# A change to a kernel

A Trainium2 kernel in raw Bass. Each change is traced through the code before it is run; then its result is given, and at the end why.

## The inputs

From the reference program:

~~~python
kernel_name = 'mk_perceiver_d2_seqx_r8_8d0760'
~~~

The reference program's inputs, by name, type and shape:

~~~text
x: float32 [32, 64, 256]
ctx_512: float32 [32, 1601, 64]
L0_xattn_Wq: float32 [256, 256]
L0_xattn_Wkv_expand: float32 [512, 64]
L0_xattn_Wout: float32 [256, 256]
L0_attn_Wq: float32 [256, 256]
L0_attn_bq: float32 [256]
L0_attn_Wk: float32 [256, 256]
L0_attn_bk: float32 [256]
L0_attn_Wv: float32 [256, 256]
L0_attn_bv: float32 [256]
L0_attn_Wo: float32 [256, 256]
L0_attn_bo: float32 [256]
L0_ffn_w1: float32 [1024, 256]
L0_ffn_w2: float32 [256, 1024]
L1_xattn_Wq: float32 [2048, 256]
L1_xattn_w_kc_q: float32 [16, 128, 192]
L1_xattn_w_kc_kv: float32 [16, 128, 64]
L1_xattn_W_qr: float32 [16, 192, 64]
L1_xattn_W_kr: float32 [16, 64, 64]
L1_xattn_Wo: float32 [256, 2048]
L1_attn_Wq: float32 [256, 256]
L1_attn_Wk: float32 [256, 256]
L1_attn_Wv: float32 [256, 256]
L1_attn_Wo: float32 [256, 256]
L1_ffn_gate_w: float32 [16, 256]
L1_ffn_sgate_w: float32 [1, 256]
L1_ffn_w13: float32 [16, 352, 256]
L1_ffn_w2: float32 [16, 256, 176]
L1_ffn_shared_gate_up_w: float32 [1408, 256]
L1_ffn_shared_down_w: float32 [256, 704]
~~~

## The kernel

This version passes the check below. Parts that the changes do not touch are left out, as marked.

~~~python
import math
from contextlib import ExitStack
import numpy as np
import concourse.bass as bass
from concourse import mybir
F32 = mybir.dt.float32
F32R = mybir.dt.float32r
BF16 = mybir.dt.bfloat16
ALU = mybir.AluOpType
ACT = mybir.ActivationFunctionType
AX = mybir.AxisListType
P = 128
B, S, D = 32, 64, 256
# ... lines 14 to 28 left out
        self.engine, self.sem, self.base, self.n = engine, sem, 0, 0
# ... lines 30 to 39 left out
def rounds(engine, first, order, start=lambda r: None):
# ... lines 41 to 53 left out
def staggered(engine, first, body, start=lambda r: None):
# ... lines 55 to 69 left out
def small_attention(nc, sb, pb, sem, kind, name, w, x_all, const, nth, steps_before):
    ident, identb, maskb, head4, onesbd = (const[k] for k in ("ident", "identb", "maskb", "head4", "onesbd"))
    G = range(SLOTS)
    before = nth * NT
# ... lines 74 to 133 left out
    with nc.Block() as block:
# ... lines 135 to 155 left out
        def _(pe):
# ... lines 157 to 206 left out
            def scores(r, g):
# ... lines 208 to 212 left out
                for c in range(DC):
                    for u in range(2):
                        rows = slice(S * u, S * u + S)
                        for b in range(2):
                            last = pe.matmul(score[g][S * b:S * b + S, u, c * D:(c + 1) * D],
                                             qT[g][rows, c, b * S:(b + 1) * S], kbd[g][rows, c, :, b * S:(b + 1) * S],
# ... lines 219 to 311 left out
        def _(dve):
# ... lines 313 to 333 left out
            def turn(r, g):
# ... lines 335 to 362 left out
            if kind == "rope":
                staggered(dve, ((gather, 0), (gather, 1), (normalise, 0), (normalise, 1), (gather, 2), (normalise, 2),
                                (turn, 0), (turn, 1), (turn, 2), (gather, 3), (normalise, 3), (shift, 0)),
                          ((gather, 4), (shift, 1), (normalise, 4), (scale_heads, 0), (turn, 3), (update_x, 0)),
# ... lines 367 to 373 left out
CH, CK, CQ = 16, 128, 192
HALF = CQ // 2
CP = CH // 2
QW = CP * S
SKP = 1608
KQ = SKP // 4
NKT = -(-SK // P)
SKT = NKT * P
KROUNDS = 4
NSUM = NKT - 1
PIECES = 16
def context_weights(sb, prep_sb, a):
    kept = (sb("cx_wbig", [P, DC, CP, 2 * CQ]), sb("cx_mw", [P, CP, 2, 3, DCX]), sb("cx_wvo", [P, CP, D]))
    shapes = {"wq": [P, CH, D], "wkcq": [P, CH, CQ], "wqrT": [DCX, CH, 2, CQ], "wkrT": [DCX, CH, DCX],
              "wkckv": [P, CH, DCX], "woT": [P, CH, D]}
    raw = {key: prep_sb(f"cx_{key}", shape) for key, shape in shapes.items()}
    return kept, raw, [(raw[key][tuple(slice(None) for _ in shape)], a[f"cx_{key}"])
                       for key, shape in shapes.items()]
def absorb_weights(nc, sem, raw, wbig, mw, wvo):
    wq, wkcq, wqrT, wkrT, wkckv, woT = (raw[key] for key in ("wq", "wkcq", "wqrT", "wkrT", "wkckv", "woT"))
    with ExitStack() as prep:
        bank = [prep.enter_context(nc.psum_tensor(f"cx_prep{i}", [P, 512], F32)) for i in range(8)]
        s_made = sem("cx_prep_made")
        s_dve = sem("cx_prep_kept_dve")
        s_act = sem("cx_prep_kept_act")
        def big(pe, o, n):
            j, c = divmod(n, DC)
            for e in range(2):
                last = pe.matmul(o[:, e * CQ:(e + 1) * CQ], wq[:, 2 * j + e, c * P:(c + 1) * P],
                                 wkcq[:, 2 * j + e, :], start=True, stop=True)
            return last
        def rotated(pe, o, j):
            for cs in range(2):
                for e, tile, rows, cols in ((0, 0, slice(0, P), slice(0, P)), (0, 1, slice(0, 64), slice(P, CQ)),
                                            (1, 1, slice(64, P), slice(P, CQ)), (1, 2, slice(0, P), slice(0, P))):
                    at = (cs * 3 + tile) * DCX
                    last = pe.matmul(o[rows, at:at + DCX], wqrT[:, 2 * j + e, cs, cols], wkrT[:, 2 * j + e, :],
                                     start=True, stop=True)
            return last
        def values(pe, o, j):
            for e in range(2):
                last = pe.matmul(o[DCX * e:DCX * e + DCX, 0:D], wkckv[:, 2 * j + e, :], woT[:, 2 * j + e, :],
                                 start=True, stop=True)
            return last
        jobs = [(big, n, wbig[:, n % DC, n // DC, :], 2 * CQ) for n in range(CP * DC)]
        jobs += [(rotated, j, mw[:, j, :, :, :], 6 * DCX) for j in range(CP)]
        jobs += [(values, j, wvo[:, j, :], D) for j in range(CP)]
        with nc.Block() as block:
            @block.tensor
            def _(pe):
                for n, (product, j, _, _) in enumerate(jobs):
                    if n >= 8:
                        pe.wait_ge(s_act if n % 2 else s_dve, (n - 8) // 2 + 1)
                    product(pe, bank[n % 8], j).then_inc(s_made, 1)
            @block.vector
            def _(dve):
                for n, (_, _, kept, w) in enumerate(jobs):
                    if n % 2 == 0:
                        dve.wait_ge(s_made, n + 1)
                        dve.tensor_copy(kept, bank[n % 8][:, 0:w]).then_inc(s_dve, 1)
            @block.scalar
            def _(act):
                for n, (_, _, kept, w) in enumerate(jobs):
                    if n % 2 == 1:
                        act.wait_ge(s_made, n + 1)
                        act.copy(kept, bank[n % 8][:, 0:w]).then_inc(s_act, 1)
def context_attention(nc, sb, pb, sem, a, x_all, const, wbig, mw, wvo):
    ident = const["ident"]
    tab = sb("cx_tab", [P, 2, 3, S])
    kcos = sb("cx_kcos", [P, NKT, DCX])
    ksin = sb("cx_ksin", [P, NKT, DCX])
    ctx = sb("cx_ctx", [P, NKT, DCX])
    ctxr = sb("cx_ctxr", [P, NKT, DCX])
    kr = sb("cx_kr", [P, NKT, DCX])
    khl = sb("cx_khl", [P, NKT, 2, DCX])
    kp = [sb(f"cx_kp{i}", [P, SKT], F32R) for i in range(2)]
    k1 = [sb(f"cx_k1{i}", [P, SKP], F32R) for i in range(2)]
    k2 = [sb(f"cx_k2{i}", [P, SKP], F32R) for i in range(2)]
    kv = [sb(f"cx_kv{i}", [P, NKT, DCX]) for i in range(2)]
    q1 = [sb(f"cx_q1{i}", [P, 2, CP, S], F32R) for i in range(2)]
    q2 = [sb(f"cx_q2{i}", [P, 2, CP, S], F32R) for i in range(2)]
    qs = sb("cx_qs", [DCX, 2, CP, S])
    stats = sb("cx_stats", [P, 6])
    mv = sb("cx_mv", [P, 3])
# ... lines 458 to 464 stand in the diff
    ones = sb("cx_ones", [P, DCX])
    identb = sb("cx_identb", [P, P], BF16)
    mhalf = sb("cx_mhalf", [P, PIECES // 2, 2])
    nmax = sb("cx_nmax", [P, PIECES // 2])
    nmh = sb("cx_nmh", [P, PIECES // 2], BF16)
    nml = sb("cx_nml", [P, PIECES // 2], BF16)
    summed = sb("cx_summed", [P, CP, S])
    heads = sb("cx_heads", [P, CP, 2, S])
    mx = [pb(f"cx_mx{i}", [P, 2, 512]) for i in range(2)]
    st = [pb(f"cx_st{e}", [P, 512]) for e in range(2)]
    av = pb("cx_av", [P, 512])
    misc = pb("cx_misc", [P, 512])
    load(nc, sem("cx_loaded"), [(tab[:, :, :, :], a["cx_tab"]), (kcos[:, :, :], a["cx_kcos"]),
                                (ksin[:, :, :], a["cx_ksin"])])
    s_set = sem("cx_padding_set")
    s_one = sem("cx_ones_set")
    s_ctx = sem("cx_context_loaded")
    s_rope = sem("cx_context_turned")
    s_kr = sem("cx_keys_summed")
    s_kh = sem("cx_kh_kept")
    s_kl = sem("cx_kl_kept")
    s_kt = sem("cx_keys_transposed")
    s_kp = sem("cx_turned_keys_kept")
    s_kd = [sem("cx_even_keys_moved"), sem("cx_odd_keys_moved")]
    s_kv = sem("cx_kv_kept")
    s_var = sem("cx_variance")
    s_rstd = sem("cx_rstd_made")
    s_xn = sem("cx_normalised")
    s_xT = sem("cx_x_turned")
    s_xTc = sem("cx_xT_kept")
    s_big = sem("cx_big_queries")
    s_rot = sem("cx_queries_rotated")
    s_eff = sem("cx_queries_made")
    s_q1a = sem("cx_even_q1_kept")
    s_q2a = sem("cx_even_q2_kept")
    s_q1b = sem("cx_odd_q1_kept")
    s_q2b = sem("cx_odd_q2_kept")
    s_mx = sem("cx_max_scores")
    s_mr = sem("cx_max_reduced")
    s_nm = sem("cx_negated_max")
    s_row = sem("cx_max_row")
    s_rowk = sem("cx_max_row_kept")
    s_st = sem("cx_scores")
    s_exp = sem("cx_exp")
    s_av = sem("cx_values_added")
    s_acc = sem("cx_exp_sum")
    s_sum = sem("cx_denominators")
    s_rcp = sem("cx_reciprocals")
    s_avk = sem("cx_summed_kept")
    s_hd = sem("cx_heads_scaled")
    s_out = sem("cx_out")
    s_x = sem("cx_x_updated")
    s_dve = sem("cx_dve_step")
    def nk(kt):
        return min(P, SK - kt * P)
    HEADS_AT = 2
    OUT_AT = 5
    SUM_AT = 4
    KH_AT = 6
    KL_AT = 7
    TURN_AT = 7
    QUERIES_AT = 7
    NORM_AT = 10
    NEGATE_AT = 9
    ROWS_AT = 11
    def pieces(e, kt, third):
        start, end = (9, 3 * NEGATE_AT + 3) if e else (4, 3 * QUERIES_AT)
        first = lambda k: min(max(0, -(-(k - start) * PIECES // (end - start))), PIECES)
        return range(first(3 * kt + third), first(3 * kt + third + 1))
    def slot(kt):
        return kt % RING if kt < NKT - 1 else RING
    def batches(engine, before, batch):
        before()
        batch(0, 0, 0, True, True, True)
        with engine.Fori(0, NT - 2) as t:
            batch(2 * t + 1, t, 1, True, True, True)
            batch(2 * t + 2, t + 1, 0, True, True, True)
        batch(B - 3, NT - 2, 1, True, True, False)
        batch(B - 2, NT - 1, 0, False, True, False)
        batch(B - 1, NT - 1, 1, False, False, False)
    def is_first(n):
        return isinstance(n, int) and n == 0
    with nc.Block() as block:
        @block.sync
        def _(sp):
# ... lines 550 to 566 left out
            def batch(n, t, e, more, next, far):
# ... lines 568 to 574 left out
        def _(pool):
# ... lines 576 to 584 left out
                    pool.wait_ge(s_kv, n)
                pool.tensor_tensor(kr[:, :, :], ctx[:, :, :], ctxr[:, :, :], ALU.add).then_inc(s_kr, 1)
            def keep_kl(n):
                pool.wait_ge(s_kh, n + 1)
                pool.tensor_tensor(khl[:, :, 1, :], kr[:, :, :], khl[:, :, 0, :], ALU.subtract).then_inc(s_kl, 1)
            def root(t):
                pool.wait_ge(s_var, t + 1)
                pool.tensor_tensor(rstd[:, :], mv[:, 1:2], const["minus_half"][:, 0:1], ALU.pow).then_inc(s_rstd, 1)
            def add(n, kt):
                rows = slice(0, nk(kt))
                pool.wait_ge(s_exp, n * 2 * NKT + 2 * kt + 2)
                if kt == 1:
                    pool.wait_ge(s_sum, n)
                else:
                    pool.wait_ge(s_acc, n * NSUM + kt - 1)
                sofar = prob[0][rows, :, :] if kt == 1 else acc[rows, :, :]
                pool.tensor_tensor(acc[rows, :, :], sofar, prob[slot(kt)][rows, :, :], ALU.add).then_inc(s_acc, 1)
            def before():
                for i in range(2):
                    pool.memset(k2[i][DCX:P, :].bitcast(F32), 0.0).then_inc(s_set, 1)
                    pool.memset(q2[i][DCX:P, :, :, :].bitcast(F32), 0.0).then_inc(s_set, 1)
                pool.wait_ge(s_set, 4)
                for i in range(2):
                    pool.memset(k2[i][DCX:DCX + 1, :].bitcast(F32), 1.0).then_inc(s_set, 1)
                pool.wait_ge(s_set, 6)
                root(0)
                for n in range(2):
                    rotate(n, 0)
                    rotate(n, 1)
                    sum_keys(n)
                    keep_kl(n)
                root(1)
                rotate(2, 0)
                rotate(2, 1)
            def batch(n, t, e, more, next, far):
                for kt in range(1, NKT):
                    add(n, kt)
                    if kt == NORM_AT and far and e == 1:
                        root(t + 2)
                    if kt in (NORM_AT - 1, NORM_AT + 1) and far:
                        rotate(n + 3, kt // NORM_AT)
                    if kt == SUM_AT and more:
                        sum_keys(n + 2)
                    if kt == KL_AT and more:
                        keep_kl(n + 2)
            batches(pool, before, batch)
        @block.tensor
        def _(pe):
            def turn_keys(n, r):
                if r == 0:
                    pe.wait_ge(s_kl, n + 1)
                else:
                    pe.wait_ge(s_kp, KROUNDS * n + r)
                for kt in range(4 * r, min(4 * r + 4, NKT)):
                    last = pe.transpose(misc[:, kt % 4 * P:(kt % 4 + 1) * P], khl[:, kt, :, :], ident[:, :])
                last.then_inc(s_kt, 1)
            def turn_x(t):
                pe.wait_ge(s_xn, t + 1)
                if not is_first(t):
                    pe.wait_ge(s_mr, 2 * t * PIECES)
                for c in range(DC):
                    last = pe.transpose(mx[0][:, 0, c * P:(c + 1) * P], xn[:, c * P:(c + 1) * P], ident[:, :])
                last.then_inc(s_xT, 1)
            def big(t, j):
                if j == 0:
                    pe.wait_ge(s_xTc, t + 1)
                if j >= 2:
                    pe.wait_ge(s_rot, t * CP + j - 1)
                for tile in range(3):
                    for c in range(DC):
                        last = pe.matmul(mx[j % 2][:, 0, tile * P:(tile + 1) * P],
                                         wbig[:, c, j, tile * P:(tile + 1) * P], xnT[:, c, :],
                                         start=(c == 0), stop=(c == DC - 1))
                last.then_inc(s_big, 1)
            def effective(t, j):
                pe.wait_ge(s_rot, t * CP + j + 1)
                at = (j % 4) * P
                for cs in range(2):
                    for i in range(2):
                        for e in range(2):
# ... lines 665 to 678 stand in the diff
                    pe.wait_ge(s_kp, KROUNDS * (n + 1))
                    if e == 0:
                        pe.wait_ge(s_q1a, 2 * t + 2)
                        pe.wait_ge(s_q2a, 2 * t + 2)
                    else:
                        pe.wait_ge(s_q1b, t + 1)
                        pe.wait_ge(s_q2b, t + 1)
                if not (is_first(n) and i < 2):
                    pe.wait_ge(s_mr, n * PIECES + max(i - 1, 0))
                q = q1[e][:, :, :, :].rearrange("p e j s -> p (e j s)")[:, (i // 2) * P:(i // 2 + 1) * P]
                for h in range(2):
                    lo = (2 * b + h) * KQ
                    last = pe.matmul(mx[b][:, h, 0:KQ], q, kp[e][:, lo:lo + KQ], start=True, stop=True)
                last.then_inc(s_mx, 1)
            def max_rows(n, p):
                if p == 0:
                    pe.wait_ge(s_nm, n + 1)
                for i in range(4):
                    for part, (w, lo) in enumerate(((nmh, True), (nml, False))):
                        last = pe.matmul(mx[p][0:1, 0, i * P:(i + 1) * P], w[:, 4 * p + i:4 * p + i + 1], identb[:, :],
                                         start=(part == 0), stop=(part == 1))
                last.then_inc(s_row, 1)
            def scores(n, t, e, kt, p):
                keys = slice(kt * P, kt * P + nk(kt))
                g = 2 * kt + p
                if not (is_first(n) and g < 2):
                    pe.wait_ge(s_exp, n * 2 * NKT + g - 1)
                if g == 0:
                    pe.wait_ge(s_rowk, 2 * n + 2)
                    pe.wait_ge(s_kd[e], 32 * t + 32)
                pe.matmul(st[p][0:nk(kt), :], k1[e][:, keys], q1[e][:, p, :, :], start=True, stop=False)
                pe.matmul(st[p][0:nk(kt), :], k2[e][:, keys], q2[e][:, p, :, :], start=False, stop=True)\
                    .then_inc(s_st, 1)
            def values(n, e, kt):
                pe.wait_ge(s_exp, n * 2 * NKT + 2 * kt + 2)
                if kt == 0:
                    pe.wait_ge(s_kv, n + 1)
                    if not is_first(n):
                        pe.wait_ge(s_avk, n)
                for p in range(2):
                    last = pe.matmul(av[DCX * p:DCX * p + DCX, :], kv[e][0:nk(kt), kt, :],
                                     prob[slot(kt)][0:nk(kt), p, :], start=(kt == 0), stop=(kt == NKT - 1))
                last.then_inc(s_av, 1)
            def denominators(n):
                pe.wait_ge(s_acc, (n + 1) * NSUM)
                if isinstance(n, int) and n > 0:
                    pe.wait_ge(*((s_hd, n) if n % 2 else (s_x, n // 2)))
                pe.wait_ge(s_rowk, min(2 * n + 4, 2 * B) if isinstance(n, int) else 2 * n + 4)
                for p in range(2):
                    last = pe.matmul(misc[DCX * p:DCX * p + DCX, :], ones[:, :], acc[:, p, :], start=True, stop=True)
                last.then_inc(s_sum, 1)
            def out(t):
                pe.wait_ge(s_hd, 2 * t + 2)
                for j in range(CP):
                    last = pe.matmul(misc[:, 0:D], heads[:, j, :, :], wvo[:, j, :],
                                     start=(j == 0), stop=(j == CP - 1))
                last.then_inc(s_out, 1)
            def before():
                pe.wait_ge(s_set, 6)
                pe.wait_ge(s_one, 1)
                for r in range(KROUNDS):
# ... lines 740 to 746 stand in the diff
                    turn_keys(1, r)
                max_rows(0, 0)
                max_rows(0, 1)
                scores(0, 0, 0, 0, 0)
                scores(0, 0, 0, 0, 1)
# ... lines 752 to 765 stand in the diff
                            if kt == ROWS_AT and third == 1:
                                max_rows(n + 1, 0)
                                max_rows(n + 1, 1)
                    if kt == QUERIES_AT - 1 and more and e == 0:
                        turn_x(t + 1)
                    if kt == 0 and not is_first(n):
                        denominators(n - 1)
                    if kt == OUT_AT and e == 0 and not is_first(n):
                        out(t - 1)
                    if 0 <= kt - TURN_AT < KROUNDS and more:
                        if kt == TURN_AT and not is_first(n):
                            if e == 0:
                                pe.wait_ge(s_x, t)
                            else:
                                pe.wait_ge(s_hd, n)
                        turn_keys(n + 2, kt - TURN_AT)
            batches(pe, before, batch)
            denominators(B - 1)
            out(NT - 1)
        @block.scalar
        def _(act):
            def keep_kh(n):
                act.wait_ge(s_kr, n + 1)
                if not is_first(n):
                    act.wait_ge(s_kt, KROUNDS * n)
                act.copy(khl[:, :, 0, :].bitcast(F32R), kr[:, :, :]).then_inc(s_kh, 1)
            def keep_kv(n, e):
                act.wait_ge(s_kr, n + 1)
                if not isinstance(n, int) or n >= 2:
                    act.wait_ge(s_av, (n - 1) * NKT)
                act.copy(kv[e][:, :, :], kr[:, :, :]).then_inc(s_kv, 1)
            def keep_turned(n, t, e, r):
                act.wait_ge(s_kt, KROUNDS * n + r + 1)
                if r == 0 and (not isinstance(n, int) or n >= 2):
                    act.wait_ge(s_kd[e], 32 * t)
                w = P * (min(4 * r + 4, NKT) - 4 * r)
                act.copy(kp[e][:, 4 * r * P:4 * r * P + w], misc[:, 0:w]).then_inc(s_kp, 1)
            def keep_x(t):
                act.wait_ge(s_xT, t + 1)
                act.copy(xnT[:, :, :], mx[0][:, 0, 0:D]).then_inc(s_xTc, 1)
            def keep_queries(t, g):
                act.wait_ge(s_eff, t * CP + 4 * g + 4)
                if g == 0 and not is_first(t):
                    act.wait_ge(s_st, (2 * t - 1) * 2 * NKT)
                    act.wait_ge(s_q2b, t)
                for e in range(2):
                    q = mx[g][DCX * e:DCX * e + DCX, 1, :].rearrange("p (j b s) -> p j b s", b=2, s=S)
                    for up in range(2):
                        act.copy(q1[0][DCX * up:DCX * up + DCX, e, 4 * g:4 * g + 4, :], q[:, :, 0, :])
                    last = act.copy(qs[:, e, 4 * g:4 * g + 4, :], q[:, :, 1, :])
                last.then_inc(s_q1a, 1)
            def odd_queries(t):
                if not is_first(t):
                    act.wait_ge(s_st, 2 * t * 2 * NKT)
                for up in range(2):
                    last = act.copy(q1[1][DCX * up:DCX * up + DCX, :, :, :], qs[:, :, :, :])
                last.then_inc(s_q1b, 1)
            def exps(n, kt):
                rows = slice(0, nk(kt))
                for p in range(2):
                    act.wait_ge(s_st, n * 2 * NKT + 2 * kt + p + 1)
                    if p == 0 and not (is_first(n) and (kt < RING or kt == NKT - 1)):
                        if kt == NKT - 1:
                            use, m = n - 1, NKT - 1
                        elif kt < RING:
                            use, m = n - 1, NKT - 1 - RING + kt
                        else:
                            use, m = n, kt - RING
                        act.wait_ge(s_av, use * NKT + m + 1)
                        act.wait_ge(s_acc, use * NSUM + max(m, 1))
                    act.activation(prob[slot(kt)][rows, p, :], st[p][rows, :], ACT.Exp).then_inc(s_exp, 1)
            def keep_rows(n, e, p):
                act.wait_ge(s_row, 2 * n + p + 1)
                act.copy(q2[e][DCX:DCX + 1, p, :, :], mx[p][0:1, 0, :]).then_inc(s_rowk, 1)
            def keep_summed(n):
                act.wait_ge(s_av, (n + 1) * NKT)
                if not is_first(n):
                    act.wait_ge(s_hd, n)
                act.copy(summed[:, :, :], av[:, :]).then_inc(s_avk, 1)
            def before():
                act.wait_ge(s_set, 6)
                keep_kh(0)
                keep_kv(0, 0)
                for r in range(KROUNDS):
                    keep_turned(0, 0, 0, r)
                keep_x(0)
                for g in range(2):
                    keep_queries(0, g)
                keep_kh(1)
                for r in range(KROUNDS):
                    keep_turned(1, 0, 1, r)
                keep_rows(0, 0, 0)
                keep_rows(0, 0, 1)
            def batch(n, t, e, more, next, far):
                for kt in range(NKT):
                    exps(n, kt)
                    if kt == 0 and not is_first(n):
                        keep_summed(n - 1)
                    if kt == 0 and e == 0:
                        odd_queries(t)
                    if kt in (0, 1) and more and e == 1:
                        keep_queries(t + 1, kt)
                    if kt == 1 and next:
                        keep_kv(n + 1, 1 - e)
                    if kt == KH_AT and more:
                        keep_kh(n + 2)
                    if kt == QUERIES_AT and more and e == 0:
                        keep_x(t + 1)
                    if 0 <= kt - TURN_AT - 1 < KROUNDS and more:
                        keep_turned(n + 2, t + 1, e, kt - TURN_AT - 1)
                    if kt == ROWS_AT and next:
                        keep_rows(n + 1, 1 - e, 0)
                        keep_rows(n + 1, 1 - e, 1)
            batches(act, before, batch)
            keep_summed(B - 1)
        @block.vector
        def _(dve):
            step = Steps(dve, s_dve)
            def gather(t, base):
                step.start(base)
                x = x_all[:, bass.ds(t, 1), :]
                step.done(dve.bn_stats(stats[:, :], x))
                dve.memset(mv[:, 2:3], 0.0)
                step.done(dve.bn_aggr(mv[:, 0:2], stats[:, :]))
                dve.tensor_scalar(mv[:, 1:2], mv[:, 1:2], EPS, None, ALU.add).then_inc(s_var, 1)
            def normalise(t):
                x = x_all[:, bass.ds(t, 1), :]
                dve.wait_ge(s_rstd, t + 1)
                if not is_first(t):
                    dve.wait_ge(s_xT, t)
# ... lines 896 to 906 stand in the diff
                dve.wait_ge(s_q1a, 2 * t + g + 1)
                for e in range(2):
                    q = mx[g][DCX * e:DCX * e + DCX, 1, :].rearrange("p (j b s) -> p j b s", b=2, s=S)
                    last = dve.tensor_tensor(q2[0][0:DCX, e, 4 * g:4 * g + 4, :], q[:, :, 0, :],
                                             q1[0][0:DCX, e, 4 * g:4 * g + 4, :].bitcast(F32), ALU.subtract)
                last.then_inc(s_q2a, 1)
            def odd_queries(t):
                dve.wait_ge(s_q1b, t + 1)
                dve.tensor_tensor(q2[1][0:DCX, :, :, :], qs[:, :, :, :], q1[1][0:DCX, :, :, :].bitcast(F32),
                                  ALU.subtract).then_inc(s_q2b, 1)
            def reduce_max(n, i):
                dve.wait_ge(s_mx, n * PIECES + i + 1)
                dve.tensor_reduce(mhalf[:, i // 2, i % 2:i % 2 + 1], mx[i % 2][:, :, 0:KQ], AX.XY, ALU.max)\
                    .then_inc(s_mr, 1)
            def negate_max(n, base):
                step.start(base)
                dve.wait_ge(s_mr, (n + 1) * PIECES)
                step.done(dve.tensor_reduce(nmax[:, :], mhalf[:, :, :], AX.X, ALU.max, negate=True))
                step.done(dve.tensor_copy(nmh[:, :], nmax[:, :]))
                dve.tensor_tensor(nml[:, :], nmax[:, :], nmh[:, :], ALU.subtract).then_inc(s_nm, 1)
            def invert(n, half):
                dve.wait_ge(s_sum, n + 1)
                cols = slice(half * QW // 2, (half + 1) * QW // 2)
                dve.reciprocal(misc[:, cols], misc[:, cols]).then_inc(s_rcp, 1)
            def scale_heads(n, e):
                dve.wait_ge(s_rcp, 2 * n + 2)
                dve.wait_ge(s_avk, n + 1)
                dve.tensor_tensor(heads[:, :, e, :], summed[:, :, :], misc[:, :].rearrange("p (j s) -> p j s", s=S),
                                  ALU.mult).then_inc(s_hd, 1)
            def update_x(t):
                dve.wait_ge(s_out, t + 1)
                x = x_all[:, bass.ds(t, 1), :]
                dve.tensor_tensor(x, misc[:, 0:D].unsqueeze(1), x, ALU.add).then_inc(s_x, 1)
            def before():
                dve.memset(ones[:, :], 1.0)
                dve.tensor_copy(identb[:, :], ident[:, :]).then_inc(s_one, 1)
                gather(0, 0)
                normalise(0)
                for j in range(CP):
                    rotate(0, j)
                    if j == 5:
                        split(0, 0)
                split(0, 1)
                gather(1, 2)
                normalise(1)
                for i in range(PIECES):
                    reduce_max(0, i)
                negate_max(0, 4)
            def batch(n, t, e, more, next, far):
                base = 6 + 6 * t - (0 if more or e else 2)
                for kt in range(NKT):
                    for third in range(3):
                        if third < 2 and more and e == 0 and 0 <= kt - QUERIES_AT < CP // 2:
                            rotate(t + 1, 2 * (kt - QUERIES_AT) + third)
                        if next:
                            for i in pieces(e, kt, third):
                                reduce_max(n + 1, i)
                    if kt == 0 and e == 0:
                        odd_queries(t)
                    if kt in (1, 2) and more and e == 1:
                        split(t + 1, kt - 1)
                    if kt in (HEADS_AT, HEADS_AT + 1) and not is_first(n):
                        invert(n - 1, kt - HEADS_AT)
                        if kt == HEADS_AT + 1:
                            scale_heads(n - 1, 1 - e)
                    if kt == OUT_AT + 1 and e == 0 and not is_first(n):
                        update_x(t - 1)
                    if next and kt == NEGATE_AT:
                        negate_max(n + 1, base + 2 * e)
                    if kt == NORM_AT and far and e == 1:
                        gather(t + 2, base + 4)
                    if kt == NORM_AT + 2 and far and e == 1:
                        normalise(t + 2)
            batches(dve, before, batch)
            invert(B - 1, 0)
            invert(B - 1, 1)
            scale_heads(B - 1, 1)
            update_x(NT - 1)
def context_layout(inp, a, rows, spread):
    f = np.float32
# ... lines 987 to 1012 left out
def quantise_rows(dve, step, rows, q_out, amax, inv, back, tmp, signal):
    step.each(lambda g: dve.tensor_reduce(amax[g], rows[g], AX.X, ALU.max, apply_absolute_value=True))
# ... lines 1015 to 1019 left out
    step.each(lambda g: dve.tensor_scalar(tmp[g], rows[g], inv[g], ROUND, ALU.mult, ALU.add))
# ... lines 1021 to 1220 left out
    before = sb("moe_before", [P, E, E])
# ... lines 1222 to 1225 left out
def experts_mlp(nc, sb, pb, sem, x_all, const, wgu, wd, wr, before):
# ... lines 1227 to 1276 left out
    with nc.Block() as block:
# ... lines 1278 to 1289 left out
        def _(pe):
# ... lines 1291 to 1312 left out
            def turn(t, q):
# ... lines 1314 to 1332 left out
            def tile(t, g, follows):
                for e in range(NE):
                    gate_up(t, g, e)
                    if e in TURN:
                        turn(t, TURN[e])
# ... lines 1338 to 1341 left out
                turn(t, NQ - 1)
# ... lines 1343 to 1445 left out
def more_layout(inp, a, rows, spread):
    context_layout(inp, a, rows, spread)
# ... lines 1448 to 1450 left out
    a["moe_wr"] = rows(np.concatenate([inp["L1_ffn_gate_w"], inp["L1_ffn_sgate_w"]], axis=0))
# ... lines 1452 to 1497 left out
            def sb(name, shape, dt=F32):
                return stack.enter_context(nc.sbuf_tensor(name, shape, dt))
# ... lines 1500 to 1502 left out
        sb, _ = holder(whole)
# ... lines 1504 to 1557 left out
def _layout(inp):
    f = np.float32
    def rows(m):
# ... lines 1561 to 1576 left out
    a["a0_q"] = rows(inp["L0_xattn_Wq"])
# ... lines 1578 to 1580 left out
    a["a0_o"] = rows(inp["L0_xattn_Wout"])
    for ph, src in (("a1", "L0_attn"), ("a2", "L1_attn")):
        a[f"{ph}_qk"] = np.concatenate([rows(inp[f"{src}_Wq"]), rows(inp[f"{src}_Wk"])], axis=2)
        a[f"{ph}_v"] = halves(rows(inp[f"{src}_Wv"]))
        a[f"{ph}_o"] = rows(inp[f"{src}_Wo"])
# ... lines 1586 to 1594 left out
    more_layout(inp, a, rows, spread)
# ... lines 1596 to 1607 left out
~~~

## The check

Each version is built for the chip and then run in the instruction-level simulator with its race detector on. The run must end, and the outputs must be finite and agree with the reference within bounds. A version can fail by a data race, a semaphore race, a deadlock, NaN or inf, wrong values, a read of memory that it has not written, or a refusal by the build. The simulator fills memory that was never written with NaN and refuses most reads of bytes that still belong to an earlier tile.

## Change 1, to the kernel above

~~~diff
--- before.py
+++ after.py
@@ -458,7 +458,8 @@
     rstd = sb("cx_rstd", [P, 1])
     xn = sb("cx_xn", [P, D])
     xnT = sb("cx_xnT", [P, DC, P])
-    turn = [sb(f"cx_turn{i}", [P, 2, 3, 2, S]) for i in range(2)]
+    TURNS = 4
+    turn = [sb(f"cx_turn{i}", [P, 2, 3, 2, S]) for i in range(TURNS)]
     RING = 4
     prob = [sb(f"cx_prob{i}", [P, 2, QW]) for i in range(RING + 1)]
     acc = sb("cx_acc", [P, 2, QW])
@@ -665,14 +666,9 @@
                             tile = (0, 2)[e] if i == 0 else 1
                             rows = slice(0, P) if i == 0 else slice(64 * e, 64 * e + 64)
                             last = pe.matmul(mx[j // 4][DCX * e:DCX * e + DCX, 1, at:at + P],
-                                             mw[rows, j, cs, tile, :], turn[j % 2][rows, cs, tile, :, :],
+                                             mw[rows, j, cs, tile, :], turn[j % TURNS][rows, cs, tile, :, :],
                                              start=(cs == 0 and i == 0), stop=(cs == 1 and i == 1))
                 last.then_inc(s_eff, 1)
-            def queries(t, j):
-                if 2 <= j < CP + 2:
-                    effective(t, j - 2)
-                if j < CP:
-                    big(t, j)
             def max_scores(t, n, e, i):
                 b = i % 2
                 if i == 0:
@@ -740,7 +736,10 @@
                     turn_keys(0, r)
                 turn_x(0)
                 for j in range(CP + 2):
-                    queries(0, j)
+                    if j >= 2:
+                        effective(0, j - 2)
+                    if j < CP:
+                        big(0, j)
                 for i in range(PIECES):
                     max_scores(0, 0, 0, i)
                 for r in range(KROUNDS):
@@ -752,14 +751,18 @@
             def batch(n, t, e, more, next, far):
                 for kt in range(NKT):
                     for third in range(3):
+                        making = more and e == 0
                         if third == 2:
+                            if making and 0 < kt - QUERIES_AT <= CP // 2:
+                                effective(t + 1, 2 * (kt - QUERIES_AT) - 2)
+                                effective(t + 1, 2 * (kt - QUERIES_AT) - 1)
                             values(n, e, kt)
                         elif kt + 1 < NKT:
                             scores(n, t, e, kt + 1, third)
                         elif next:
                             scores(n + 1, t + e, 1 - e, 0, third)
-                        if more and e == 0 and third < 2 and 0 <= kt - QUERIES_AT <= CP // 2:
-                            queries(t + 1, 2 * (kt - QUERIES_AT) + third)
+                        if making and third < 2 and 0 <= kt - QUERIES_AT < CP // 2:
+                            big(t + 1, 2 * (kt - QUERIES_AT) + third)
                         if next:
                             for i in pieces(e, kt, third):
                                 max_scores(t + e, n + 1, 1 - e, i)
@@ -896,11 +899,11 @@
                 dve.tensor_scalar(xn[:, :], x, mv[:, 0:1], rstd[:, 0:1], ALU.subtract, ALU.mult).then_inc(s_xn, 1)
             def rotate(t, j):
                 dve.wait_ge(s_big, t * CP + j + 1)
-                if j >= 2:
-                    dve.wait_ge(s_eff, t * CP + j - 1)
+                if j >= TURNS:
+                    dve.wait_ge(s_eff, t * CP + j - TURNS + 1)
                 q = mx[j % 2][:, 0, 0:3 * P].rearrange("p (m b s) -> p m b s", b=2, s=S)
                 for cs in range(2):
-                    last = dve.tensor_tensor(turn[j % 2][:, cs, :, :, :], q,
+                    last = dve.tensor_tensor(turn[j % TURNS][:, cs, :, :, :], q,
                                              tab[:, cs, :, :].unsqueeze(2).broadcast_to([P, 3, 2, S]), ALU.mult)
                 last.then_inc(s_rot, 1)
             def split(t, g):
~~~

### Trace

1. Hunks in order.
 a) `TURNS = 4`: the `turn` list grows from 2 to 4 tiles of `[P, 2, 3, 2, S]` in SBUF.
 b) `effective` reads `turn[j % TURNS]`, and the helper `queries` is removed.
 c) The tensor queue's `before` loop inlines the same order: `effective(0, j - 2)`, then `big(0, j)`.
 d) The tensor queue's `batch`: `big` stays in thirds 0 and 1 of kt 7 to 10. `effective` moves to third 2 of kt 8 to 11, two at a time, ahead of `values`. Banks touched are `mx[*]` halves 0 and 1; semaphores are s_rot, s_eff, s_big and, for big 0, s_xTc.
 e) `rotate` on the vector queue waits on s_eff only from j = 4, with value `t * CP + j - TURNS + 1`, and writes `turn[j % TURNS]`.

2. Space. One tile is 2·3·2·64·4 = 3072 bytes per partition, so the growth is 6144 bytes. The other tenants (the shared constants, `x_all`, any weights held by the outer stack) are in left-out lines, so the total cannot be formed. A refusal stays possible and is not shown. Shapes and dtypes of the new tiles match the old ones, and `TURNS` is a local of the enclosing function, defined before the closures use it.

3. Reuse of the `turn` slots. Rotate 4 writes slot 0, last read by effective 0. It waits for `t * CP + 1`, the count that effective 0's last matmul raises. Rotate 7 writes slot 3 and waits for t·8 + 4, which is effective 3. Rotates 0 to 3 carry no s_eff wait. For tile t+1 their slots were last read by effectives 4 to 7 of tile t. Does anything order those? `big(t+1, 0)` follows all of tile t's effectives on the tensor queue, where the PSUM page of the Trainium skill says matmuls start and complete in program order. Rotate 0 waits for that big through `dve.wait_ge(s_big, t * CP + j + 1)`. That closes slots 0 to 3.

4. Can the queues lock? Steady trip with local counts:
 - kt 7: big 0, big 1.
 - kt 8: big 2 (rot ≥ 1), big 3 (rot ≥ 2), effective 0 (rot ≥ 1), effective 1 (rot ≥ 2).
 - kt 9: big 4 (rot ≥ 3), big 5 (rot ≥ 4), effectives 2 and 3 (rot ≥ 3, 4).
 - kt 10: big 6 needs rot 5, and rotate 4 needs eff 1, issued at kt 8. Big 7 needs rot 6, and rotate 5 needs eff 2, also from kt 8. Then effectives 4 and 5.
 - kt 11: effectives 6 and 7 need rot 7 and 8. Rotates 6 and 7 need eff 3 and 4, issued at kt 9.
 All eight bigs and eight effectives are issued, and every awaited count has an earlier producer. In `before`, big j follows effective j−2, so rotate j's demand for eff j−3 is met too. No cycle appears here.

5. `mx` half 0 between successive bigs. Big j writes `mx[j % 2][:, 0, ...]`, last read by rotate j−2, and `pe.wait_ge(s_rot, t * CP + j - 1)` covers exactly that rotate. The pair big 0 and big 1 relies on `turn_x(t + 1)`, which waits for s_mr at (2t+2)·16, all the maxima of batch n+1. For e = 0, `pieces` runs k from 4 and puts piece 15 at k = 19, so `max_scores` ends at kt 6. Those bigs are clear.

6. `mx` half 1. Effective j writes `mx[j // 4][..., 1, ...]`, a separate bank from half 0. Its previous readers were those maxima, already waited for by `turn_x`. `keep_queries` for this tile reads after s_eff at 4 and at 8. Moving effectives 6 and 7 to third 2 of kt 11 leaves these orders in force.

7. `max_rows` shares half 0: it writes `mx[p][0:1, 0, i * P:(i + 1) * P]` at `kt == ROWS_AT and third == 1`, that is kt 11, third 1. What orders it after the last rotates of the same tile? In the removed text, `queries` ran at kt 11 in thirds 0 and 1, giving effectives 6 and 7. Effective 7's `pe.wait_ge(s_rot, t * CP + j + 1)` demanded all eight rotates, and it stood ahead of `max_rows` in third 1. In the new text effectives 6 and 7 come in third 2, after `max_rows`. The wait for rot 7 and 8 has therefore moved behind the write.

8. Do other waits give that order? Before `max_rows(n + 1, 0)` the highest s_rot count required on the tensor queue is (t + 1)·8 + 6, from big 7 and from effective 5. That covers rotates 0 to 5. Rotate 6 reads `mx[0][:, 0, 0:3 * P]` and rotate 7 reads `mx[1][:, 0, 0:3 * P]`; neither is covered.
 The wait in `max_rows` itself is `pe.wait_ge(s_nm, n + 1)`, called with n+1. The vector queue raises that count in `negate_max` at kt 9, after rotates 4 and 5, while rotates 6 and 7 come at kt 10. So s_nm arrives too early to cover them.

9. Indirect paths. Between kt 10 third 1 and kt 11 third 1 the tensor queue also meets `scores` and `values` (s_exp) and `turn_keys` with r = 3 (s_kp). Those counts come from the scalar queue. For e = 0 in that stretch it waits on s_st, s_av, s_acc and s_kt. The s_acc side is gpsimd, whose `root` wait on s_var exists only for e = 1, and whose s_sum comes from the tensor queue. `keep_queries`, which waits for s_eff, is also for e = 1. None leads back to rotate 6 or 7 of tile t+1.

10. First occurrence: batch 0 (t = 0, e = 0, more and next true). The PE may write partition 0 of `mx[0]` half 0, columns 0 to 511, while the vector engine's rotate 6 of tile 1 still reads columns 0 to 383 of that bank, partition 0 included. `max_rows(1, 1)` does the same against rotate 7 in `mx[1]`. The PSUM page of the Trainium skill says a TensorE write and a VectorE access in one bank and quadrant are not arbitrated and raise a collision. If the write wins, row 0 of the query products is replaced as well, but that is a consequence of the missing order. In `before` the fault is absent, since effective 7 precedes `max_scores` and `max_rows` there.

11. Weighing. The slot counts, the deadlock question and the half 1 accesses close. The SBUF total is undetermined. The unordered pair `max_rows` against rotates 6 and 7 has no edge in any printed line and recurs in each even batch with `more` true. Wrong values would come after it. The forecast is a data race on the first half-bank of `mx`.

Verdict before the run: it fails with a data race (chance of passing: 4 in 100).

### Result

The version failed with a data race.

~~~text
PsumBankConflict: PSUM bank conflict (core 0): PE WRITE(cx_mx0) and the earlier DVE READ(cx_mx0) both use PSUM bank 0, partitions 0-31, and nothing orders them: the earlier instruction is DVE instruction #829 and engine PE is only synchronized with DVE instructions through #827.
Prior Instruction I-6139 : DVE TensorTensor out=[dt.float32@cx_turn2_set+384:[[768, 128], [1, 384]]] in=[dt.float32@cx_mx0_set:[[1024, 128], [1, 384]], dt.float32@cx_tab_set+192:[[384, 128], [64, 3], [0, 2], [1, 64]]] op=AluOpType.mult  update:S[cx_queries_rotated]++1
Current Instruction I-3616 :  PE Matmult wait:S[cx_negated_max]>=2 out=[dt.float32@cx_mx0_set:[[1024, 1], [1, 128]]] in=[dt.bfloat16@cx_identb_set:[[128, 128], [1, 128]], dt.bfloat16@cx_nmh_set:[[8, 128], [1, 1]]] start_tensor_calc=True stop_tensor_calc=False tile_size=(128, 32) tile_position=(0, 0) 
~~~

## Trying a fix

Steps 7, 8 and 10 found it: the Matmult behind `cx_negated_max>=2` is `max_rows(1, 0)`, and DVE #829, reading `cx_mx0` into `cx_turn2`, is rotate 6 of tile 1. The repair must order rotates 6 and 7 before `max_rows`; a wait there leaves `effective` in third 2.

~~~diff
--- before.py
+++ after.py
@@ -768,4 +768,6 @@
                                 max_scores(t + e, n + 1, 1 - e, i)
                             if kt == ROWS_AT and third == 1:
+                                if making:
+                                    pe.wait_ge(s_rot, (t + 2) * CP)
                                 max_rows(n + 1, 0)
                                 max_rows(n + 1, 1)
~~~

The count `(t + 2) * CP` covers all eight rotates of tile t+1, so both banks are free before `max_rows`. The new risk is a deadlock, but rotates 6 and 7 need only bigs 6 and 7 from kt 10 and effectives up to 3 from kt 9, all issued before the wait. The run got past the build, so space holds. A later hidden fault remains possible, yet the other bank and slot orders recount clean. Chance of passing: 92 in 100.

The patched version passed the check.

The run confirms that with the added wait the check finds no race and no deadlock; the patched version was not run on a chip. The patch cures the fault. It holds `max_rows(n + 1, 0)` for rotate 7 as well, though its bank needs only rotate 6, and gives up that overlap. Moving effectives 6 and 7 back ahead of `max_rows`, or `max_rows` behind them, would also serve.

## Why change 1 failed

The rule, from the message and the PSUM page of the Trainium skill, is that two engines on one bank and quadrant must be ordered. Before the change, effective 7's wait on `s_rot` protected `max_rows`, from ahead of it in the same third. A chip can be harmed (not run): the page says colliding accesses are not arbitrated, raise an error and mostly give the reader wrong data.

The trace in hindsight. The forecast was right. Steps 7 and 8 decided it, and they hold. Step 10 named the pair that the message prints; its second pair, `max_rows(1, 1)` against rotate 7, is not reported, but the patched version's wait covers it.

Step 2 rested on left-out lines. Its doubt about space is settled: the failing version reached the simulator's race check, and the patched version keeps the four `turn` tiles. The passing run also gives no deadlock with the new order, in agreement with step 4.

To carry over. When an instruction that carries a semaphore wait is moved later on its queue, check each access now left ahead of it: that access may have been ordered after another engine's work only by that wait.
